# A change to a kernel

A Trainium2 kernel in raw Bass for eight cores. Each change is traced through the code before it is run; then its result is given, and at the end why.

## The inputs

From the reference program:

~~~python
kernel_name = 'mk_macaron_d1_jaxref_1024_a3c2a1'
def setup_inputs(seed: int = 0):
    np.random.seed(seed)
    _w = jnp.asarray
    def _L0_attn_setup():
        import jax, jax.numpy as jnp
        import numpy as np
        import math
        N_HEADS, D_HEAD, D_MODEL = (16, 64, 1024)
        B, S = (4, 2048)
        NEG_MASK = -100000.0
        key = jax.random.key(seed)
        ks = jax.random.split(key, 9)
        bound = math.sqrt(6.0 / (D_MODEL + D_HEAD))
        def w(k):
            return jax.random.uniform(k, (N_HEADS, D_MODEL, D_HEAD), jnp.float32, -bound, bound)
        return {'x': jax.random.normal(ks[0], (B, S, D_MODEL), jnp.float32), 'Q_w': w(ks[1]), 'Q_b': jnp.zeros((N_HEADS, D_HEAD), jnp.float32), 'K_w': w(ks[2]), 'K_b': jnp.zeros((N_HEADS, D_HEAD), jnp.float32), 'V_w': w(ks[3]), 'V_b': jnp.zeros((N_HEADS, D_HEAD), jnp.float32), 'O_w': jax.random.uniform(ks[4], (N_HEADS, D_HEAD, D_MODEL), jnp.float32, -bound, bound), 'O_b': jnp.zeros((D_MODEL,), jnp.float32)}
    _L0_attn_in = _L0_attn_setup()
    def _L0_ffn_setup():
        import jax, jax.numpy as jnp
        import numpy as np
        D_MODEL, D_FF, RANK = (1024, 4096, 256)
        B, S = (4, 4096)
        key = jax.random.key(seed)
        ks = jax.random.split(key, 7)
        return {'x': jax.random.normal(ks[0], (B, S, D_MODEL), dtype=jnp.float32), 'U1': jax.random.normal(ks[1], (D_MODEL, RANK), dtype=jnp.float32) * 0.02, 'V1': jax.random.normal(ks[2], (RANK, D_FF), dtype=jnp.float32) * 0.02, 'b1': jnp.zeros((D_FF,), dtype=jnp.float32), 'U2': jax.random.normal(ks[3], (D_FF, RANK), dtype=jnp.float32) * 0.02, 'V2': jax.random.normal(ks[4], (RANK, D_MODEL), dtype=jnp.float32) * 0.02, 'b2': jnp.zeros((D_MODEL,), dtype=jnp.float32)}
    _L0_ffn_in = _L0_ffn_setup()
    _d = {
        "L0_attn_x": _L0_attn_in["x"],
        "L0_attn_Q_w": _L0_attn_in["Q_w"],
        "L0_attn_Q_b": _L0_attn_in["Q_b"],
        "L0_attn_K_w": _L0_attn_in["K_w"],
        "L0_attn_K_b": _L0_attn_in["K_b"],
        "L0_attn_V_w": _L0_attn_in["V_w"],
        "L0_attn_V_b": _L0_attn_in["V_b"],
        "L0_attn_O_w": _L0_attn_in["O_w"],
        "L0_attn_O_b": _L0_attn_in["O_b"],
        "L0_ffn_U1": _L0_ffn_in["U1"],
        "L0_ffn_V1": _L0_ffn_in["V1"],
        "L0_ffn_b1": _L0_ffn_in["b1"],
        "L0_ffn_U2": _L0_ffn_in["U2"],
        "L0_ffn_V2": _L0_ffn_in["V2"],
        "L0_ffn_b2": _L0_ffn_in["b2"],
    }
    _x0 = _d["L0_attn_x"]
    _d["L0_attn_x"] = jax.random.normal(jax.random.fold_in(jax.random.key(seed), 1), (8, 2048, 1024), dtype=_x0.dtype)
    del _x0
    return _d
~~~

## The kernel

This version passes the check below. Parts that the changes do not touch are left out, as marked.

~~~python
import numpy as np
import ml_dtypes
import concourse.bass as bass
import concourse.mybir as mybir
from concourse.bass_utils import run_bass_kernel_spmd
F32 = mybir.dt.float32
BF16 = mybir.dt.bfloat16
AF = mybir.ActivationFunctionType
OP = mybir.AluOpType
AX = mybir.AxisListType
S = 2048
D = 1024
NM = D // 128
NP = 8
RK = 256
DF = 4096
NF = DF // 128
TC = 512
NCH = S // TC
EPS = 1e-5
KB = 1024
LAG = 3
C_B1, C_B2, C_QB, C_KB, C_OB, NCOL = 0, 32, 40, 48, 56, 64
class Signal:
    def __init__(self, name, step=1):
        self.name, self.step = name, step
        self.sem, self.n, self.value = None, 0, {}
    def begin(self, nc):
        self.sem, self.n = (nc.alloc_semaphore(self.name) if nc else None), 0
    def mark(self, key):
        self.n += self.step
        self.value[key] = self.n
        return self.sem, self.step
    def at(self, key):
        return self.sem, self.value.get(key, 0)
class Counting:
    def same(self, *args, **kw):
        return self
# ... lines 39 to 41 left out
    def __init__(self, e):
        self.e, self.seen = e, {}
    def wait_ge(self, sem, value):
        if value > self.seen.get(id(sem), 0):
            self.seen[id(sem)] = value
            self.e.wait_ge(sem, value)
def build_nc():
    nc = bass.Bass("TRN2", target_bir_lowering=False, dynamic_dma_scratch_size=2048)
    def dram(name, shape, dt=F32, kind="ExternalInput"):
        return nc.dram_tensor(name, shape, dt, kind=kind).ap()
# ... lines 52 to 70 left out
    def region(size):
        o = pos[0]
        pos[0] += size
        assert pos[0] <= 229344, pos[0]
        return o
    def at(name, shape, dt, off):
        return nc.alloc_sbuf_tensor_at(name, [128] + shape, dt, offset=off)
    R_X, R_YB, R_AT = region(64 * KB), region(32 * KB), region(32 * KB)
    R_V, R_QK, R_PT, R_W = region(24 * KB), region(24 * KB), region(8 * KB), region(16 * KB)
    R_SQ, R_RS, R_VAR = region(8 * KB), region(4 * KB), region(4 * KB)
    R_C = region(5 * KB)
    x = at("x", [NCH, NM, TC], F32, R_X)
    yb = at("yb", [NCH, NM, TC], BF16, R_YB)
    attn = at("attn", [NCH, NP, TC], BF16, R_AT)
    sq = at("sq", [NM, TC], BF16, R_SQ)
# ... lines 86 to 89 left out
    cols = at("cols", [NCOL], F32, R_C + 2 * KB)
    small = at("small", [32], F32, R_C + 2 * KB + 256)
    vbr = at("vbr", [512], F32, R_C + 3 * KB)
    ones = cbf[:, 0, :]
    blk2 = cbf[:, 1, :]
    mask = cbf[:, 2:4, :]
    epsc = small[:, 0:1]
# ... lines 97 to 100 left out
    ps = nc.alloc_psum_tensor("ps", [128, 8, 512], F32)
# ... lines 102 to 105 left out
    NST = 6
# ... lines 107 to 110 left out
    sq1 = at("sq1", [NM, TC], BF16, R_W + 8 * KB)
    mean2 = at("mean2", [TC], F32, R_V + 12 * KB)
    xc = at("xc", [2, 2, TC], F32, R_V + 14 * KB)
    V = [at(f"V{i}", [16, 2, 192], BF16, R_V + 12 * KB * i) for i in range(2)]
    QZ = [at(f"QZ{i}", [2, S], BF16, R_QK + 12 * KB * i) for i in range(2)]
    KM = [at(f"KM{i}", [S], BF16, R_QK + 12 * KB * i + 8 * KB) for i in range(2)]
    pt = at("pt", [4, 2, TC], BF16, R_PT)
    wqk = at("wqk", [2, NM, 128], BF16, R_W)
    wvb = at("wvb", [NM, 256], BF16, R_W + 4 * KB)
    wst = at("wst", [2, NM, 128], F32, R_W + 8 * KB)
    nsq_a = at("nsq_a", [4, TC], BF16, R_SQ)
    nsq_b = at("nsq_b", [4, TC], BF16, R_PT)
    LR = [at("LR0", [TC], F32, R_RS + 2 * KB), at("LR1", [TC], F32, R_VAR + 2 * KB)]
# ... lines 124 to 133 left out
    def flat(ap):
        return ap.rearrange("p a b -> p (a b)")
    def tiles(n, c):
        return (yb[:, c] if n < 3 else xb3[c % 2][:, :, :]), (sq1 if n == 1 and c else sq)
    plan = []
    def do(name, *args):
        plan.append((name,) + args)
    bank_n = [0]
    def main_bank():
        bank_n[0] += 1
        return 6 + bank_n[0] % 2
    def side_bank():
        return 6 + (bank_n[0] + 1) % 2
    def qk_units(p, which, ch, q="dve"):
        b = main_bank()
        for k in range(NM):
            do("qk", p, which, ch, k, b, q)
            yield
    def v_units(gr, kt0):
        b = main_bank()
        for u in range(8):
            do("v", gr, kt0, u, b)
            yield
    def o_units(c, m, b=None):
        b = main_bank() if b is None else b
        for k in range(NP):
            do("o", c, m, k, b)
            yield
    def norm_units(p, which, ch):
        do("norm", p, which, ch, side_bank())
        yield
    def bound_units(p):
        do("bound_out", p, side_bank())
        yield
    def mid(p, main, which):
        for u, _ in enumerate(main, 1):
            yield
            if u == 4:
                for w, ch in which:
                    yield from norm_units(p, w, ch)
    def go(units):
        for _ in units:
            pass
    extra = {}
    def put(c, s, name, *args):
        extra.setdefault(NF * c + s, []).append((name,) + args)
    def ffn_steps(n):
        g_end = NCH * NF
        for g in range(g_end + 2):
            if g < g_end:
                do("v1", n, g)
            for name, *args in extra.pop(g, []):
                if name == "go":
                    go(args[0]())
                else:
                    do(name, *args)
            if g >= 2:
                u = g - 2
                if u % NF == 1:
                    do("u2", n, u - 1)
                if u % NF:
                    do("u2", n, u)
        assert not extra
# ... lines 197 to 212 left out
    put(0, 31, "cast_v2")
    for c in range(1, NCH):
        for m in range(8):
            put(c, 3 + (3 * m) // 2, "tile", 1, c - 1, m, (7, 5, 6)[m % 3])
            if m % 2:
                put(c, 3 + (3 * m) // 2, "prep", 2, c - 1, m // 2)
        put(c, 17, "stat", 2, c - 1, 7, 5)
# ... lines 220 to 228 left out
            if i < 2:
                put(c, 26 + (3 * i) // 2, "center", c - 1, i + 2)
    put(1, 9, "keep")
    put(1, 20, "v_ones", 0)
    put(2, 20, "q_zeros", 1)
    put(3, 1, "load_qk", 0, 0)
    put(3, 1, "load_qk", 0, 1)
    put(3, 1, "load_vb", 0)
    put(3, 1, "load_cf")
    for w in range(2):
        put(3, 6 + w, "cast_qk", 0, w)
    for j in range(2):
        put(3, 14, "load_v", 0, j)
        put(3, 20, "cast_v", 0, j)
    for kt in (0, 2):
        put(3, 23, "go", lambda kt=kt: v_units(0, kt))
    for w in range(2):
        put(3, 24, "load_qk", 1, w)
    ffn_steps(1)
    do("q_zeros", 0)
    go(qk_units(0, 0, 0))
    for m in range(NM):
        do("tile", 1, 3, m, (5, 3, 4, 0, 1, 2)[m % 6])
        if m % 2:
            do("prep", 2, 3, m // 2)
    for kt in (4, 6, 8):
        go(v_units(0, kt))
    do("stat", 2, 3, 5, 3)
    for i in range(2):
        do("center", 3, i)
    do("root2")
    go(qk_units(0, 1, 0, "act"))
    go(mid(0, qk_units(0, 0, 1), [(0, 0)]))
    for i in range(4):
        do("scale", 3, i)
        if i < 2:
            do("center", 3, i + 2)
    do("v_ones", 1)
    go(mid(0, qk_units(0, 1, 1, "act"), [(1, 0)]))
    go(mid(0, qk_units(0, 0, 2), [(0, 1)]))
    go(mid(0, qk_units(0, 1, 2, "act"), [(1, 1)]))
    go(mid(0, v_units(0, 10), [(0, 2)]))
    go(mid(0, qk_units(0, 0, 3), [(1, 2)]))
    go(qk_units(0, 1, 3, "act"))
    go(mid(0, v_units(0, 12), [(0, 3)]))
    go(mid(0, v_units(0, 14), [(1, 3)]))
    do("bound", 0)
    go(bound_units(0))
    ORDER = [(0, 0), (1, 0), (0, 1), (1, 1), (2, 0), (2, 1), (3, 0), (3, 1)]
    ORDER7 = [(0, 0), (0, 1), (1, 0), (1, 1), (2, 0), (2, 1), (3, 0), (3, 1)]
    steps = []
# ... lines 280 to 283 left out
    NS = len(steps)
    pair_end = {p: max(i for i in range(NS) if steps[i][0] == p) for p in range(NP)}
    def window(p):
        gr = p // 2 + 1
# ... lines 288 to 293 left out
        def last_norm():
            yield from norms[7]
            do("bound", p + 1)
        side = dict(zip((1, 2, 4, 5, 6, 7, 8) if gr < 4 else (1, 2, 3, 4, 5, 6, 7), norms))
        after = {}
# ... lines 299 to 316 left out
        for n, main in enumerate(mains):
# ... lines 318 to 365 left out
    def pull(upto):
        nonlocal acc
        while acc < upto:
            if next(win, "end") == "end":
                return
            acc += 1
# ... lines 372 to 425 left out
    def signal(name, step=1):
        signals.append(Signal(name, step))
        return signals[-1]
    ld_cb, ld_cf, ld_cols, ld_vb = (signal("ld_" + n, 16) for n in ("cb", "cf", "cols", "vb"))
    ld_x = [[signal(f"ld_x{c}{i}", 16) for i in range(4)] for c in range(NCH)]
    ld_stg = [signal(f"ld_stg{i}", 16) for i in range(NST)]
    ld_wst = [signal(f"ld_wst{i}", 16) for i in range(2)]
    ld_wos = [signal(f"ld_wos{i}", 16) for i in range(3)]
    kept = {n: signal("kept_" + n, 16) for n in ("v1", "u2", "u1", "v2")}
    again = {n: signal("again_" + n, 16) for n in ("v1", "u2", "u1", "v2")}
    stored = signal("stored", 16)
    u1_colsum, mean_mm, square_mm, u1_mm, v1_mm, u2_mm, v2_mm = (signal(n) for n in (
        "u1_colsum", "mean_mm", "square_mm", "u1_mm", "v1_mm", "u2_mm", "v2_mm"))
    qk_mm, v_mm, norm_mm, bound_mm, s_mm, av_mm, o_mm = (signal(n) for n in (
        "qk_mm", "v_mm", "norm_mm", "bound_mm", "s_mm", "av_mm", "o_mm"))
    sq_act, mean_sq, mean_kept, root_ln, root, gelu, qm_act, k_act = (signal(n) for n in (
        "sq_act", "mean_sq", "mean_kept", "root_ln", "root", "gelu", "qm_act", "k_act"))
    bound_ln, bound_root, exped, den_ln, den_inv = (signal(n) for n in (
        "bound_ln", "bound_root", "exped", "den_ln", "den_inv"))
    u1_cast, u1_ready, v1_cast, v2_cast, b2_half = (signal(n) for n in (
        "u1_cast", "u1_ready", "v1_cast", "v2_cast", "b2_half"))
    xb_dve, sq_dve, var_dve, pb_dve, qm_dve, x_add, y_dve = (signal(n) for n in (
        "xb_dve", "sq_dve", "var_dve", "pb_dve", "qm_dve", "x_add", "y_dve"))
    x_centered, qk_dve, nsq_dve, nmax_dve, bound_dve, nbias_dve, v_dve, attn_dve, wo_dve, x_attn = (
        signal(n) for n in ("x_centered", "qk_dve", "nsq_dve", "nmax_dve", "bound_dve", "nbias_dve",
                            "v_dve", "attn_dve", "wo_dve", "x_attn"))
    eps_set, u2_cast, xb_pool, sq_pool, w_cast, ones_set, zeros_set, masked = (signal(n) for n in (
        "eps_set", "u2_cast", "xb_pool", "sq_pool", "w_cast", "ones_set", "zeros_set", "masked"))
    def xb_made(n, c, i):
        return (xb_pool if n == 2 and c == NCH - 1 else xb_dve).at((n, c, i))
    def sq_made(n, c, i):
        if (n, c) == (1, 0) or (n, c) == (2, NCH - 1):
            return sq_act.at((n, c, i))
        return (sq_dve if n == 1 else sq_pool).at((n, c, i))
    def root_made(n, c):
        if n == 1:
            return root.at((1, c - 1) if c else (1, -1))
        if n == 2:
            return root.at((1, c + 1))
        return root.at((3, c))
    def qk_made(p, which, ch):
        return (k_act if which == 1 and p == 0 else qk_dve).at((p, which, ch))
    def pt_made(i):
        return (masked if steps[i][3] >= steps[i][4] - 2 else exped).at(i)
    def sq_before(n, c):
        if n == 1:
            return (1, c - 1) if c > 1 else None
        if n == 2:
            return (2, c - 1) if c else (1, 0)
        return (3, c - 1) if c else None
    STG = [("u1", 0), ("u1", 1)] + [(k, j) for j in range(8) for k in ("v1", "u2")] + [("v2", 0), ("v2", 1)]
    SLOT = {key: n % NST for n, key in enumerate(STG)}
    STG_CAST = {"u1": u1_ready, "v1": v1_cast, "u2": u2_cast, "v2": v2_cast}
    PIECE = {("q", p): (0, wqk[:, 0]) for p in range(NP)} | {("k", p): (1, wqk[:, 1]) for p in range(NP)} | {
        ("v", gr, j): (j, wvb[:, :, 128 * j:128 * (j + 1)]) for gr in range(4) for j in range(2)}
    FFN = {1: (u1b, v1b, u2b, v2b, hb, pb, qm), 3: (u1c, v1c, u2c, v2c, hb2, pb2, qm2)}
    def tensor(e):
        w = Waiter(e)
        freed = {}
        def bank(b):
            if b in freed:
                sig, key = freed[b]
                w.wait_ge(*sig.at(key))
        def sums(n, c, b, src, sig):
            for k in range(NM):
                if sig is mean_mm:
                    w.wait_ge(*xb_made(n, c, k // 2))
                else:
                    w.wait_ge(*sq_made(n, c, k // 2))
                i = e.matmul(ps[:, b, :], ones, src[:, k, :], start=(k == 0), stop=(k == NM - 1))
            i.then_inc(*sig.mark((n, c)))
        def u1_half(n, c, m, b):
            bank(b)
            if n == 1:
                w.wait_ge(*u1_ready.at(1))
            else:
                w.wait_ge(*again["u1"].at(0))
            u1 = FFN[n][0]
            for k in range(NM):
                i = e.matmul(ps[:, b, :], u1[:, k, 128 * m:128 * (m + 1)], tiles(n, c)[0][:, k, :],
                             start=(k == 0), stop=(k == NM - 1))
            i.then_inc(*u1_mm.mark((n, c, m)))
            freed[b] = pb_dve, (n, c, m)
# ... lines 509 to 513 left out
        freed[0] = u1_ready, 1
        def first_sums(i, b, src):
            for k in (2 * i, 2 * i + 1):
                mm = e.matmul(ps[:, b, :], ones, src[:, k, :], start=(k == 0), stop=(k == NM - 1))
            return mm
# ... lines 519 to 535 left out
        freed[5], freed[6] = (mean_sq, (1, 0)), (var_dve, (1, 0))
        freed[7], freed[3] = (pb_dve, (1, 0, 0)), (pb_dve, (1, 0, 1))
        for name, *a in plan:
# ... lines 539 to 590 left out
                bank(b2)
                sums(n, c, b2, tiles(n, c)[1], square_mm)
                freed[b1], freed[b2] = (mean_kept if n == 2 else mean_sq, (n, c)), (var_dve, (n, c))
            elif name == "stat_mean":
                n, c, b = a
                bank(b)
                sums(n, c, b, tiles(n, c)[0], mean_mm)
# ... lines 598 to 615 left out
            elif name == "qk":
                p, which, ch, k, b, q = a
                if k == 0:
                    w.wait_ge(*w_cast.at(("qk"[which], p)))
                    w.wait_ge(*y_dve.at((ch, 3)))
                    bank(b)
                i = e.matmul(ps[:, b, :], wqk[:, which, k, :], yb[:, ch, k, :], start=(k == 0), stop=(k == NM - 1))
                if k == NM - 1:
                    i.then_inc(*qk_mm.mark((p, which, ch)))
                    freed[b] = (k_act if q == "act" else qk_dve), (p, which, ch)
            elif name == "norm":
                p, which, ch, b = a
                w.wait_ge(*nsq_dve.at((p, which, ch)))
# ... lines 629 to 642 left out
            elif name == "v":
                gr, kt0, u, b = a
                if u == 0:
                    w.wait_ge(*w_cast.at(("v", gr, 1)))
                    w.wait_ge(*y_dve.at((kt0 // 4, 3)))
                    bank(b)
                kt = kt0 + u // 4
                o, t = 256 * (u // 4), 128 * (kt % 4)
                for k in (2 * (u % 4), 2 * (u % 4) + 1):
                    i = e.matmul(ps[:, b, o:o + 256], yb[:, kt // 4, k, t:t + 128], wvb[:, k, :],
# ... lines 653 to 703 left out
    def scalar(e):
        w = Waiter(e)
        def mean_square(n, c):
            s = 1 if n == 2 else 0
            w.wait_ge(*mean_mm.at((n, c)))
            if n == 2:
                w.wait_ge(*y_dve.at((c - 1, 3)))
            else:
                w.wait_ge(*pb_dve.at((n, c - 1, 1)))
            e.activation(rstd[:, s, :], ps[:, MEAN_BANK[n, c], :], AF.Square).then_inc(*mean_sq.mark((n, c)))
            if n == 2:
                for key in STG[-NST:]:
                    w.wait_ge(*STG_CAST[key[0]].at(key[1]))
                w.wait_ge(*x_centered.at((c - 1, 3)))
                e.activation(mean2[:, :], ps[:, MEAN_BANK[n, c], :], AF.Copy).then_inc(*mean_kept.mark((n, c)))
        def inverse(lo, hi, key):
            e.activation(var[:, lo:hi, :], var[:, lo:hi, :], AF.Ln, bias=epsc).then_inc(*root_ln.mark(key))
            w.wait_ge(*root_ln.at(key))
            e.activation(rstd[:, lo:hi, :], var[:, lo:hi, :], AF.Exp, scale=-0.5).then_inc(*root.mark(key))
# ... lines 723 to 732 left out
        for name, *a in plan:
# ... lines 734 to 755 left out
            elif name == "prep":
                n, c, i = a
                if (n, c) == (2, NCH - 1):
                    w.wait_ge(*xb_made(n, c, i))
                    w.wait_ge(*square_mm.at(sq_before(n, c)))
                    e.activation(sq[:, 2 * i:2 * i + 2, :], yb[:, c, 2 * i:2 * i + 2, :],
                                 AF.Square).then_inc(*sq_act.mark((n, c, i)))
            elif name == "stat":
                mean_square(a[0], a[1])
            elif name == "stat_mean_sq":
                mean_square(*a)
            elif name == "break1":
# ... lines 768 to 771 left out
                if hi == 2:
                    w.wait_ge(*var_dve.at((2, c - 1)))
                inverse(lo, hi, (1, c))
            elif name == "root2":
                w.wait_ge(*var_dve.at((2, NCH - 1)))
                inverse(1, 2, (1, NCH))
            elif name == "root3":
# ... lines 779 to 784 left out
            elif name == "qk":
                p, which, ch, k, b, q = a
                if k == NM - 1 and q == "act":
                    w.wait_ge(*qk_mm.at((p, which, ch)))
                    w.wait_ge(*zeros_set.at((1, 1)))
                    e.activation(KM[1][:, TC * ch:TC * (ch + 1)], ps[:, b, :], AF.Identity,
                                 bias=cols[:, C_KB + p:C_KB + p + 1]).then_inc(*k_act.mark((p, which, ch)))
            elif name == "bound":
                p = a[0]
                w.wait_ge(*bound_dve.at((p, 2)))
# ... lines 795 to 828 left out
    def vector(e):
        w = Waiter(e)
        def cast_x(n, c, i):
            xb = tiles(n, c)[0]
            e.tensor_copy(xb[:, 2 * i:2 * i + 2, :], x[:, c, 2 * i:2 * i + 2, :]).then_inc(*xb_dve.mark((n, c, i)))
        def variance(n, c):
            s = 1 if n == 2 else 0
            w.wait_ge(*mean_sq.at((n, c)))
            w.wait_ge(*square_mm.at((n, c)))
            e.tensor_tensor(var[:, s, :], ps[:, SQUARE_BANK[n, c], :], rstd[:, s, :],
                            OP.subtract).then_inc(*var_dve.mark((n, c)))
        def scale_p(n, c, m, b):
            w.wait_ge(*u1_mm.at((n, c, m)))
            w.wait_ge(*root_made(n, c))
            if c >= 2:
                w.wait_ge(*v1_mm.at((n, NF * (c - 1) - 1)))
            elif n == 3:
                for j in range(5, 8):
                    w.wait_ge(*wo_dve.at(j))
            e.tensor_tensor(FFN[n][5][:, c % 2, m, :], ps[:, b, :], rstd[:, 0, :],
                            OP.mult).then_inc(*pb_dve.mark((n, c, m)))
# ... lines 850 to 863 left out
        def cast_v1(j):
            w.wait_ge(*ld_stg[SLOT["v1", j]].at(("v1", j)))
            e.tensor_copy(flat(v1b[:, j]), stg[:, SLOT["v1", j], :]).then_inc(*v1_cast.mark(j))
# ... lines 867 to 872 left out
        for name, *a in plan:
# ... lines 874 to 889 left out
                    e.tensor_copy(v2b[:, r, :], stg[:, SLOT["v2", r], :]).then_inc(*v2_cast.mark(r))
# ... lines 891 to 939 left out
            elif name == "scale":
                c, i = a
                w.wait_ge(*root_made(2, c))
                w.wait_ge(*mean_mm.at((2, c)))
                for j in range(4):
                    w.wait_ge(*sq_made(2, c, j))
                w.wait_ge(*x_centered.at((c, i)))
                e.tensor_tensor(yb[:, c, 2 * i:2 * i + 2, :], xc[:, i % 2],
                                rstd[:, 1:2, :].broadcast_to([128, 2, TC]), OP.mult).then_inc(*y_dve.mark((c, i)))
            elif name == "center":
                c, i = a
                w.wait_ge(*x_add.at((1, c, NM - 1)))
                w.wait_ge(*mean_kept.at((2, c)))
                w.wait_ge(*y_dve.at((c, i - 2) if i >= 2 else (c - 1, i + 2)))
                e.tensor_tensor(xc[:, i % 2], x[:, c, 2 * i:2 * i + 2, :],
                                mean2[:, :].unsqueeze(1).broadcast_to([128, 2, TC]),
                                OP.subtract).then_inc(*x_centered.mark((c, i)))
            elif name == "qk":
# ... lines 958 to 963 left out
                if q == "dve":
# ... lines 965 to 975 left out
                    else:
                        i = e.tensor_scalar(KM[s][:, csl], ps[:, b, :], cols[:, C_KB + p:C_KB + p + 1], None, OP.add)
                    i.then_inc(*qk_dve.mark((p, which, ch)))
                w.wait_ge(*qk_made(p, which, ch))
                if NSQ[p, which, ch] < 4:
                    for key in ("v1", "u2", "u1", "v2"):
                        w.wait_ge(*kept[key].at(0))
                else:
                    w.wait_ge(*norm_mm.at(NSQ_KEY[NSQ[p, which, ch] - 4]))
                if which == 0:
                    for h in range(2):
# ... lines 987 to 995 left out
                e.tensor_reduce(nmax[:, j:j + 1], ps[:, b, :], AX.X, OP.max).then_inc(*nmax_dve.mark((p, which, ch)))
            elif name == "bound":
                p = a[0]
                w.wait_ge(*nmax_dve.at((p, 1, 3)))
                e.tensor_reduce(ucol[:, 0:2], nmax.rearrange("p (a b) -> p a b", a=2), AX.X,
                                OP.max).then_inc(*bound_dve.mark((p, 0)))
                w.wait_ge(*bound_dve.at((p, 0)))
                e.scalar_tensor_tensor(ucol[:, 2:3], ucol[:, 0:1], 1e-12, ucol[:, 1:2],
# ... lines 1004 to 1047 left out
    def gpsimd(e):
        w = Waiter(e)
        def cast_u2(j):
            w.wait_ge(*ld_stg[SLOT["u2", j]].at(("u2", j)))
            e.tensor_copy(flat(u2b[:, 4 * j:4 * j + 4, :]), stg[:, SLOT["u2", j], :]).then_inc(*u2_cast.mark(j))
        def cast_weight(key):
            slot, dst = PIECE[key]
            e.tensor_copy(dst, wst[:, slot]).then_inc(*w_cast.mark(key))
        e.memset(epsc, EPS).then_inc(*eps_set.mark(0))
        cast_u2(0)
        for name, *a in plan:
            if name == "cast_w":
                cast_u2(a[0])
            elif name == "prep":
# ... lines 1062 to 1068 left out
                elif n > 1:
# ... lines 1070 to 1072 left out
                    else:
                        for key in NSQ_KEY[-4:]:
                            w.wait_ge(*norm_mm.at(key))
                    e.tensor_tensor(sqn[:, 2 * i:2 * i + 2, :], t, t, OP.mult).then_inc(*sq_pool.mark((n, c, i)))
            elif name == "v_ones":
                for key in STG[-NST:]:
                    w.wait_ge(*STG_CAST[key[0]].at(key[1]))
                if a[0] == 1:
                    w.wait_ge(*y_dve.at((NCH - 1, 3)))
                e.memset(V[a[0]][:, :, :, 64:128], 1.0).then_inc(*ones_set.mark(a[0]))
            elif name == "q_zeros":
                s = a[0]
                if s == 0:
                    w.wait_ge(*u2_mm.at((1, NCH * NF - 1)))
                    w.wait_ge(*gelu.at((1, NCH * NF - 1)))
                    w.wait_ge(*w_cast.at(("v", 0, 1)))
                w.wait_ge(*sq_pool.at((2, s and 1 or 2, 3)))
                for h in range(2):
                    if h:
                        w.wait_ge(*zeros_set.at((s, 0)))
                    e.memset(QZ[s][64 - 64 * h:128 - 64 * h, h, :], 0.0).then_inc(*zeros_set.mark((s, h)))
                w.wait_ge(*zeros_set.at((s, 1)))
            elif name == "cast_qk":
                p, which = a
                key = ("qk"[which], p)
                w.wait_ge(*ld_wst[which].at(key))
                if p:
                    w.wait_ge(*qk_mm.at((p - 1, which, NCH - 1)))
                cast_weight(key)
            elif name == "cast_v":
                gr, j = a
                w.wait_ge(*ld_wst[j].at(("v", gr, j)))
                if gr:
                    w.wait_ge(*v_mm.at((gr - 1, 14)))
                cast_weight(("v", gr, j))
# ... lines 1108 to 1115 left out
    def sync(e):
        w = Waiter(e)
        staged = []
        stood = {}
        def load_x(c, i):
            e.dma_start(x[:, c, 2 * i:2 * i + 2, :], d_x[c, :, 2 * i:2 * i + 2, :]).then_inc(*ld_x[c][i].mark(0))
        def stage(key, src):
            n = len(staged)
            if n >= NST:
                was = STG[n - NST]
                w.wait_ge(*STG_CAST[was[0]].at(was[1]))
            assert STG[n] == key
            staged.append(key)
            e.dma_start(stg[:, n % NST, :], src).then_inc(*ld_stg[n % NST].mark(key))
        def load_w(j):
            stage(("v1", j), flat(d_v1[j]))
            stage(("u2", j), flat(d_u2[j]))
        def load_weight(key, src):
            slot = PIECE[key][0]
            if slot in stood:
                w.wait_ge(*w_cast.at(stood[slot]))
            else:
                w.wait_ge(*square_mm.at((1, NCH - 1)))
            stood[slot] = key
            e.dma_start(wst[:, slot], src).then_inc(*ld_wst[slot].mark(key))
        def load_wo(m):
            if m >= 3:
                w.wait_ge(*wo_dve.at(m - 3))
            w.wait_ge(*av_mm.at(pair_end[5]))
            e.dma_start(wos[:, m % 3], d_wo[m]).then_inc(*ld_wos[m % 3].mark(m))
# ... lines 1146 to 1210 left out
                e.dma_start(d_out[c, :, m, :], x[:, c, m, :]).then_inc(*stored.mark((c, m)))
        w.wait_ge(*stored.at((NCH - 1, NM - 1)))
    MEAN_BANK, SQUARE_BANK = {(1, 0): 5}, {(1, 0): 6}
    NSQ, NSQ_KEY = {}, []
    UNIT = {it: (p, c, h) for p, c, h, r, n, it in steps}
    for name, *a in plan:
        if name == "stat":
            MEAN_BANK[a[0], a[1]], SQUARE_BANK[a[0], a[1]] = a[2], a[3]
        elif name == "stat_mean":
            MEAN_BANK[a[0], a[1]] = a[2]
        elif name == "stat_square":
            SQUARE_BANK[a[0], a[1]] = a[2]
        elif name == "qk" and a[3] == NM - 1:
            NSQ[tuple(a[:3])] = len(NSQ_KEY)
            NSQ_KEY.append(tuple(a[:3]))
    for program in (sync, tensor, scalar, vector, gpsimd):
        program(Counting())
    for s in signals:
        s.begin(nc)
# ... lines 1230 to 1239 left out
    def proj(w):
        w = w.transpose(1, 0, 2).reshape(NM, 128, NP, 128)
        return np.ascontiguousarray(w.transpose(2, 1, 0, 3))
    cols = np.zeros((128, NCOL), np.float32)
# ... lines 1244 to 1257 left out
        u1=c(f("ffn_U1").reshape(2, 4, 128, RK).transpose(0, 2, 1, 3)),
        v1=c(f("ffn_V1").reshape(2, 128, 8, 512).transpose(2, 1, 0, 3)),
        u2=c(f("ffn_U2").reshape(8, 4, 128, RK).transpose(0, 2, 1, 3)),
        v2=c(f("ffn_V2").reshape(2, 128, D)),
        wq=proj(f("attn_Q_w")), wk=proj(f("attn_K_w")), wv=proj(f("attn_V_w")),
        wo=c(f("attn_O_w").reshape(NP, 128, NM, 128).transpose(2, 1, 0, 3)),
        cols=cols, vb=c(f("attn_V_b").reshape(1, D)),
        cbf=cbf.astype(ml_dtypes.bfloat16), cf=cf)
    return [dict(common, x=c(x[b].reshape(NCH, TC, NM, 128).transpose(0, 3, 2, 1))) for b in range(8)]
def kernel(**inputs):
    in_maps = host_inputs(inputs)
    nc = build_nc()
    res = run_bass_kernel_spmd(nc, in_maps, core_ids=list(range(8)))
    out = np.empty((8, S, D), np.float32)
    for b in range(8):
        out[b] = res.results[b]["out"].transpose(0, 3, 2, 1).reshape(S, D)
    return out
~~~

## The check

Each version is built for the chip and then run in the instruction-level simulator with its race detector on. The run must end, and the outputs must be finite and agree with the reference within bounds. A version can fail by a data race, a semaphore race, a deadlock, NaN or inf, wrong values, a read of memory that it has not written, or a refusal by the build. The simulator fills memory that was never written with NaN and refuses most reads of bytes that still belong to an earlier tile.

## Change 1, to the kernel above

~~~diff
--- before.py
+++ after.py
@@ -1,3 +1,4 @@
+from itertools import islice
 import numpy as np
 import ml_dtypes
 import concourse.bass as bass
@@ -111,6 +112,8 @@
     sq1 = at("sq1", [NM, TC], BF16, R_W + 8 * KB)
     mean2 = at("mean2", [TC], F32, R_V + 12 * KB)
     xc = at("xc", [2, 2, TC], F32, R_V + 14 * KB)
+    xcl = at("xcl", [2, 2, TC], F32, R_W + 8 * KB)
+    wst0 = at("wst0", [3, NM, 128], F32, R_V)
     V = [at(f"V{i}", [16, 2, 192], BF16, R_V + 12 * KB * i) for i in range(2)]
     QZ = [at(f"QZ{i}", [2, S], BF16, R_QK + 12 * KB * i) for i in range(2)]
     KM = [at(f"KM{i}", [S], BF16, R_QK + 12 * KB * i + 8 * KB) for i in range(2)]
@@ -144,13 +147,13 @@
         return 6 + bank_n[0] % 2
     def side_bank():
         return 6 + (bank_n[0] + 1) % 2
-    def qk_units(p, which, ch, q="dve"):
-        b = main_bank()
+    def qk_units(p, which, ch, q="dve", b=None):
+        b = main_bank() if b is None else b
         for k in range(NM):
             do("qk", p, which, ch, k, b, q)
             yield
-    def v_units(gr, kt0):
-        b = main_bank()
+    def v_units(gr, kt0, b=None):
+        b = main_bank() if b is None else b
         for u in range(8):
             do("v", gr, kt0, u, b)
             yield
@@ -165,14 +168,8 @@
     def bound_units(p):
         do("bound_out", p, side_bank())
         yield
-    def mid(p, main, which):
-        for u, _ in enumerate(main, 1):
-            yield
-            if u == 4:
-                for w, ch in which:
-                    yield from norm_units(p, w, ch)
-    def go(units):
-        for _ in units:
+    def go(units, n=None):
+        for _ in islice(units, n):
             pass
     extra = {}
     def put(c, s, name, *args):
@@ -184,7 +181,7 @@
                 do("v1", n, g)
             for name, *args in extra.pop(g, []):
                 if name == "go":
-                    go(args[0]())
+                    go(*args)
                 else:
                     do(name, *args)
             if g >= 2:
@@ -213,7 +210,7 @@
     put(0, 31, "cast_v2")
     for c in range(1, NCH):
         for m in range(8):
-            put(c, 3 + (3 * m) // 2, "tile", 1, c - 1, m, (7, 5, 6)[m % 3])
+            put(c, 3 + (3 * m) // 2, "tile", 1, c - 1, m, (7, 5, 6)[m % 3] if c < NCH - 1 else (7, 5)[m % 2])
             if m % 2:
                 put(c, 3 + (3 * m) // 2, "prep", 2, c - 1, m // 2)
         put(c, 17, "stat", 2, c - 1, 7, 5)
@@ -229,51 +226,80 @@
             if i < 2:
                 put(c, 26 + (3 * i) // 2, "center", c - 1, i + 2)
     put(1, 9, "keep")
-    put(1, 20, "v_ones", 0)
+    put(1, 20, "load_vb", 0)
+    put(1, 20, "load_cf")
+    for w in range(2):
+        put(1, 20, "load_qk", 0, w)
+        put(2, 1 + w, "cast_qk", 0, w)
+    for j in range(2):
+        put(1, 20, "load_v", 0, j)
+        put(2, 6 + 3 * j, "cast_v", 0, j)
+    put(2, 14, "v_ones", 0)
     put(2, 20, "q_zeros", 1)
-    put(3, 1, "load_qk", 0, 0)
-    put(3, 1, "load_qk", 0, 1)
-    put(3, 1, "load_vb", 0)
-    put(3, 1, "load_cf")
-    for w in range(2):
-        put(3, 6 + w, "cast_qk", 0, w)
-    for j in range(2):
-        put(3, 14, "load_v", 0, j)
-        put(3, 20, "cast_v", 0, j)
-    for kt in (0, 2):
-        put(3, 23, "go", lambda kt=kt: v_units(0, kt))
-    for w in range(2):
-        put(3, 24, "load_qk", 1, w)
+    def fill(s, n, units, each=2):
+        for k in range(n):
+            put(3, s + k, "go", units, each)
+    fill(1, 4, v_units(0, 0, 6))
+    fill(6, 4, v_units(0, 2, 6))
+    fill(11, 4, qk_units(0, 0, 0, b=6))
+    fill(16, 4, qk_units(0, 1, 0, b=6))
+    put(3, 20, "norm", 0, 0, 0, 5)
+    fill(21, 4, qk_units(0, 0, 1, b=7))
+    put(3, 24, "norm", 0, 1, 0, 5)
+    fill(25, 4, qk_units(0, 1, 1, b=6))
+    put(3, 29, "norm", 0, 0, 1, 5)
+    v4 = v_units(0, 4, 7)
+    fill(32, 1, v4, 4)
+    fill(33, 1, v4, 3)
     ffn_steps(1)
-    do("q_zeros", 0)
-    go(qk_units(0, 0, 0))
+    k2, v6, v8 = qk_units(0, 1, 2, "act", 6), v_units(0, 6, 5), v_units(0, 8, 7)
+    do("warm")
+    go(v4)
+    go(k2, 4)
     for m in range(NM):
-        do("tile", 1, 3, m, (5, 3, 4, 0, 1, 2)[m % 6])
+        do("tile", 1, 3, m, (3, 4, 0)[m % 3])
         if m % 2:
             do("prep", 2, 3, m // 2)
-    for kt in (4, 6, 8):
-        go(v_units(0, kt))
-    do("stat", 2, 3, 5, 3)
-    for i in range(2):
+        if m == 1:
+            go(k2)
+    do("norm", 0, 1, 1, 7)
+    go(v6, 2)
+    for i in range(4):
+        do("last_sum", i, 1, 2)
+        if i < 3:
+            go(v6, 2)
+    do("stat_mean_sq", 2, 3)
+    do("stat_var", 2, 3)
+    for i in range(4):
         do("center", 3, i)
     do("root2")
-    go(qk_units(0, 1, 0, "act"))
-    go(mid(0, qk_units(0, 0, 1), [(0, 0)]))
     for i in range(4):
         do("scale", 3, i)
-        if i < 2:
-            do("center", 3, i + 2)
+    go(v6)
+    go(v8)
+    go(qk_units(0, 0, 2, "act", 6))
+    v10 = v_units(0, 10, 3)
+    q3, k3 = qk_units(0, 0, 3, "act", 4), qk_units(0, 1, 3, "dve", 0)
+    for i in range(4):
+        go(v10, 2)
+        go(q3, 2)
+        go(k3, 2)
+        if i == 0:
+            do("norm", 0, 1, 2, 1)
+        elif i == 2:
+            do("norm", 0, 0, 2, 2)
+    do("q_zeros", 0)
     do("v_ones", 1)
-    go(mid(0, qk_units(0, 1, 1, "act"), [(1, 0)]))
-    go(mid(0, qk_units(0, 0, 2), [(0, 1)]))
-    go(mid(0, qk_units(0, 1, 2, "act"), [(1, 1)]))
-    go(mid(0, v_units(0, 10), [(0, 2)]))
-    go(mid(0, qk_units(0, 0, 3), [(1, 2)]))
-    go(qk_units(0, 1, 3, "act"))
-    go(mid(0, v_units(0, 12), [(0, 3)]))
-    go(mid(0, v_units(0, 14), [(1, 3)]))
+    for w in range(2):
+        do("load_qk", 1, w)
+    go(v_units(0, 12, 6))
+    do("norm", 0, 1, 3, 5)
+    v14 = v_units(0, 14, 7)
+    go(v14, 4)
+    do("norm", 0, 0, 3, 1)
     do("bound", 0)
-    go(bound_units(0))
+    go(v14)
+    do("bound_out", 0, 6)
     ORDER = [(0, 0), (1, 0), (0, 1), (1, 1), (2, 0), (2, 1), (3, 0), (3, 1)]
     ORDER7 = [(0, 0), (0, 1), (1, 0), (1, 1), (2, 0), (2, 1), (3, 0), (3, 1)]
     steps = []
@@ -430,6 +456,7 @@
     ld_x = [[signal(f"ld_x{c}{i}", 16) for i in range(4)] for c in range(NCH)]
     ld_stg = [signal(f"ld_stg{i}", 16) for i in range(NST)]
     ld_wst = [signal(f"ld_wst{i}", 16) for i in range(2)]
+    ld_wst0 = [signal(f"ld_wst0{i}", 16) for i in range(3)]
     ld_wos = [signal(f"ld_wos{i}", 16) for i in range(3)]
     kept = {n: signal("kept_" + n, 16) for n in ("v1", "u2", "u1", "v2")}
     again = {n: signal("again_" + n, 16) for n in ("v1", "u2", "u1", "v2")}
@@ -438,8 +465,8 @@
         "u1_colsum", "mean_mm", "square_mm", "u1_mm", "v1_mm", "u2_mm", "v2_mm"))
     qk_mm, v_mm, norm_mm, bound_mm, s_mm, av_mm, o_mm = (signal(n) for n in (
         "qk_mm", "v_mm", "norm_mm", "bound_mm", "s_mm", "av_mm", "o_mm"))
-    sq_act, mean_sq, mean_kept, root_ln, root, gelu, qm_act, k_act = (signal(n) for n in (
-        "sq_act", "mean_sq", "mean_kept", "root_ln", "root", "gelu", "qm_act", "k_act"))
+    sq_act, mean_sq, mean_kept, root_ln, root, gelu, qm_act, qk_act = (signal(n) for n in (
+        "sq_act", "mean_sq", "mean_kept", "root_ln", "root", "gelu", "qm_act", "qk_act"))
     bound_ln, bound_root, exped, den_ln, den_inv = (signal(n) for n in (
         "bound_ln", "bound_root", "exped", "den_ln", "den_inv"))
     u1_cast, u1_ready, v1_cast, v2_cast, b2_half = (signal(n) for n in (
@@ -449,8 +476,8 @@
     x_centered, qk_dve, nsq_dve, nmax_dve, bound_dve, nbias_dve, v_dve, attn_dve, wo_dve, x_attn = (
         signal(n) for n in ("x_centered", "qk_dve", "nsq_dve", "nmax_dve", "bound_dve", "nbias_dve",
                             "v_dve", "attn_dve", "wo_dve", "x_attn"))
-    eps_set, u2_cast, xb_pool, sq_pool, w_cast, ones_set, zeros_set, masked = (signal(n) for n in (
-        "eps_set", "u2_cast", "xb_pool", "sq_pool", "w_cast", "ones_set", "zeros_set", "masked"))
+    eps_set, u2_cast, xb_pool, sq_pool, w_cast, ones_set, zeros_set, masked, x_centered_pool = (signal(n) for n in (
+        "eps_set", "u2_cast", "xb_pool", "sq_pool", "w_cast", "ones_set", "zeros_set", "masked", "x_centered_pool"))
     def xb_made(n, c, i):
         return (xb_pool if n == 2 and c == NCH - 1 else xb_dve).at((n, c, i))
     def sq_made(n, c, i):
@@ -464,7 +491,11 @@
             return root.at((1, c + 1))
         return root.at((3, c))
     def qk_made(p, which, ch):
-        return (k_act if which == 1 and p == 0 else qk_dve).at((p, which, ch))
+        return (qk_act if BY_ACT[p, which, ch] else qk_dve).at((p, which, ch))
+    def centered(c, i):
+        if c == NCH - 1 and i >= 2:
+            return x_centered_pool.at((c, i)), xcl[:, i - 2]
+        return x_centered.at((c, i)), xc[:, i % 2]
     def pt_made(i):
         return (masked if steps[i][3] >= steps[i][4] - 2 else exped).at(i)
     def sq_before(n, c):
@@ -478,6 +509,11 @@
     STG_CAST = {"u1": u1_ready, "v1": v1_cast, "u2": u2_cast, "v2": v2_cast}
     PIECE = {("q", p): (0, wqk[:, 0]) for p in range(NP)} | {("k", p): (1, wqk[:, 1]) for p in range(NP)} | {
         ("v", gr, j): (j, wvb[:, :, 128 * j:128 * (j + 1)]) for gr in range(4) for j in range(2)}
+    EARLY = {("q", 0): 0, ("k", 0): 1, ("v", 0, 0): 2, ("v", 0, 1): 0}
+    def staged_weight(key):
+        if key in EARLY:
+            return wst0[:, EARLY[key]], ld_wst0[EARLY[key]]
+        return wst[:, PIECE[key][0]], ld_wst[PIECE[key][0]]
     FFN = {1: (u1b, v1b, u2b, v2b, hb, pb, qm), 3: (u1c, v1c, u2c, v2c, hb2, pb2, qm2)}
     def tensor(e):
         w = Waiter(e)
@@ -591,6 +627,23 @@
                 bank(b2)
                 sums(n, c, b2, tiles(n, c)[1], square_mm)
                 freed[b1], freed[b2] = (mean_kept if n == 2 else mean_sq, (n, c)), (var_dve, (n, c))
+            elif name == "last_sum":
+                i, b1, b2 = a
+                key = 2, NCH - 1
+                if i == 0:
+                    bank(b1)
+                    bank(b2)
+                w.wait_ge(*xb_made(*key, i))
+                for k in (2 * i, 2 * i + 1):
+                    mm = e.matmul(ps[:, b1, :], ones, yb[:, NCH - 1, k, :], start=(k == 0), stop=(k == NM - 1))
+                if i == 3:
+                    mm.then_inc(*mean_mm.mark(key))
+                w.wait_ge(*sq_made(*key, i))
+                for k in (2 * i, 2 * i + 1):
+                    mm = e.matmul(ps[:, b2, :], ones, sq[:, k, :], start=(k == 0), stop=(k == NM - 1))
+                if i == 3:
+                    mm.then_inc(*square_mm.mark(key))
+                    freed[b1], freed[b2] = (mean_kept, key), (var_dve, key)
             elif name == "stat_mean":
                 n, c, b = a
                 bank(b)
@@ -617,12 +670,12 @@
                 p, which, ch, k, b, q = a
                 if k == 0:
                     w.wait_ge(*w_cast.at(("qk"[which], p)))
-                    w.wait_ge(*y_dve.at((ch, 3)))
                     bank(b)
+                w.wait_ge(*y_dve.at((ch, k // 2)))
                 i = e.matmul(ps[:, b, :], wqk[:, which, k, :], yb[:, ch, k, :], start=(k == 0), stop=(k == NM - 1))
                 if k == NM - 1:
                     i.then_inc(*qk_mm.mark((p, which, ch)))
-                    freed[b] = (k_act if q == "act" else qk_dve), (p, which, ch)
+                    freed[b] = (qk_act if q == "act" else qk_dve), (p, which, ch)
             elif name == "norm":
                 p, which, ch, b = a
                 w.wait_ge(*nsq_dve.at((p, which, ch)))
@@ -644,8 +697,8 @@
                 gr, kt0, u, b = a
                 if u == 0:
                     w.wait_ge(*w_cast.at(("v", gr, 1)))
-                    w.wait_ge(*y_dve.at((kt0 // 4, 3)))
                     bank(b)
+                w.wait_ge(*y_dve.at((kt0 // 4, u % 4)))
                 kt = kt0 + u // 4
                 o, t = 256 * (u // 4), 128 * (kt % 4)
                 for k in (2 * (u % 4), 2 * (u % 4) + 1):
@@ -756,9 +809,9 @@
             elif name == "prep":
                 n, c, i = a
                 if (n, c) == (2, NCH - 1):
-                    w.wait_ge(*xb_made(n, c, i))
+                    w.wait_ge(*x_add.at((1, c, 2 * i + 1)))
                     w.wait_ge(*square_mm.at(sq_before(n, c)))
-                    e.activation(sq[:, 2 * i:2 * i + 2, :], yb[:, c, 2 * i:2 * i + 2, :],
+                    e.activation(sq[:, 2 * i:2 * i + 2, :], x[:, c, 2 * i:2 * i + 2, :],
                                  AF.Square).then_inc(*sq_act.mark((n, c, i)))
             elif name == "stat":
                 mean_square(a[0], a[1])
@@ -772,6 +825,8 @@
                 if hi == 2:
                     w.wait_ge(*var_dve.at((2, c - 1)))
                 inverse(lo, hi, (1, c))
+            elif name == "warm":
+                e.activation(small[:, 25:26], epsc, AF.Ln)
             elif name == "root2":
                 w.wait_ge(*var_dve.at((2, NCH - 1)))
                 inverse(1, 2, (1, NCH))
@@ -787,8 +842,15 @@
                 if k == NM - 1 and q == "act":
                     w.wait_ge(*qk_mm.at((p, which, ch)))
                     w.wait_ge(*zeros_set.at((1, 1)))
-                    e.activation(KM[1][:, TC * ch:TC * (ch + 1)], ps[:, b, :], AF.Identity,
-                                 bias=cols[:, C_KB + p:C_KB + p + 1]).then_inc(*k_act.mark((p, which, ch)))
+                    csl = slice(TC * ch, TC * (ch + 1))
+                    if which == 0:
+                        for h in range(2):
+                            r = slice(64 * h, 64 * h + 64)
+                            i = e.activation(QZ[1][r, h, csl], ps[r, b, :], AF.Identity,
+                                             bias=cols[r, C_QB + p:C_QB + p + 1])
+                    else:
+                        i = e.activation(KM[1][:, csl], ps[:, b, :], AF.Identity, bias=cols[:, C_KB + p:C_KB + p + 1])
+                    i.then_inc(*qk_act.mark((p, which, ch)))
             elif name == "bound":
                 p = a[0]
                 w.wait_ge(*bound_dve.at((p, 2)))
@@ -943,11 +1005,14 @@
                 w.wait_ge(*mean_mm.at((2, c)))
                 for j in range(4):
                     w.wait_ge(*sq_made(2, c, j))
-                w.wait_ge(*x_centered.at((c, i)))
-                e.tensor_tensor(yb[:, c, 2 * i:2 * i + 2, :], xc[:, i % 2],
+                made, pair = centered(c, i)
+                w.wait_ge(*made)
+                e.tensor_tensor(yb[:, c, 2 * i:2 * i + 2, :], pair,
                                 rstd[:, 1:2, :].broadcast_to([128, 2, TC]), OP.mult).then_inc(*y_dve.mark((c, i)))
             elif name == "center":
                 c, i = a
+                if c == NCH - 1 and i >= 2:
+                    continue
                 w.wait_ge(*x_add.at((1, c, NM - 1)))
                 w.wait_ge(*mean_kept.at((2, c)))
                 w.wait_ge(*y_dve.at((c, i - 2) if i >= 2 else (c - 1, i + 2)))
@@ -978,8 +1043,8 @@
                     i.then_inc(*qk_dve.mark((p, which, ch)))
                 w.wait_ge(*qk_made(p, which, ch))
                 if NSQ[p, which, ch] < 4:
-                    for key in ("v1", "u2", "u1", "v2"):
-                        w.wait_ge(*kept[key].at(0))
+                    w.wait_ge(*kept["u1"].at(0))
+                    w.wait_ge(*u1_mm.at((1, NCH - 1, 1)))
                 else:
                     w.wait_ge(*norm_mm.at(NSQ_KEY[NSQ[p, which, ch] - 4]))
                 if which == 0:
@@ -1051,8 +1116,7 @@
             w.wait_ge(*ld_stg[SLOT["u2", j]].at(("u2", j)))
             e.tensor_copy(flat(u2b[:, 4 * j:4 * j + 4, :]), stg[:, SLOT["u2", j], :]).then_inc(*u2_cast.mark(j))
         def cast_weight(key):
-            slot, dst = PIECE[key]
-            e.tensor_copy(dst, wst[:, slot]).then_inc(*w_cast.mark(key))
+            e.tensor_copy(PIECE[key][1], staged_weight(key)[0]).then_inc(*w_cast.mark(key))
         e.memset(epsc, EPS).then_inc(*eps_set.mark(0))
         cast_u2(0)
         for name, *a in plan:
@@ -1074,10 +1138,19 @@
                         for key in NSQ_KEY[-4:]:
                             w.wait_ge(*norm_mm.at(key))
                     e.tensor_tensor(sqn[:, 2 * i:2 * i + 2, :], t, t, OP.mult).then_inc(*sq_pool.mark((n, c, i)))
+            elif name == "center":
+                c, i = a
+                if c == NCH - 1 and i >= 2:
+                    w.wait_ge(*x_add.at((1, c, NM - 1)))
+                    w.wait_ge(*mean_kept.at((2, c)))
+                    w.wait_ge(*square_mm.at((1, NCH - 1)))
+                    e.tensor_tensor(xcl[:, i - 2], x[:, c, 2 * i:2 * i + 2, :],
+                                    mean2[:, :].unsqueeze(1).broadcast_to([128, 2, TC]),
+                                    OP.subtract).then_inc(*x_centered_pool.mark((c, i)))
             elif name == "v_ones":
-                for key in STG[-NST:]:
-                    w.wait_ge(*STG_CAST[key[0]].at(key[1]))
-                if a[0] == 1:
+                if a[0] == 0:
+                    w.wait_ge(*w_cast.at(("v", 0, 1)))
+                else:
                     w.wait_ge(*y_dve.at((NCH - 1, 3)))
                 e.memset(V[a[0]][:, :, :, 64:128], 1.0).then_inc(*ones_set.mark(a[0]))
             elif name == "q_zeros":
@@ -1085,8 +1158,10 @@
                 if s == 0:
                     w.wait_ge(*u2_mm.at((1, NCH * NF - 1)))
                     w.wait_ge(*gelu.at((1, NCH * NF - 1)))
-                    w.wait_ge(*w_cast.at(("v", 0, 1)))
-                w.wait_ge(*sq_pool.at((2, s and 1 or 2, 3)))
+                    w.wait_ge(*v2_mm.at((1, NCH - 1, NM - 1)))
+                    w.wait_ge(*x_centered_pool.at((NCH - 1, 3)))
+                else:
+                    w.wait_ge(*ones_set.at(0))
                 for h in range(2):
                     if h:
                         w.wait_ge(*zeros_set.at((s, 0)))
@@ -1095,13 +1170,13 @@
             elif name == "cast_qk":
                 p, which = a
                 key = ("qk"[which], p)
-                w.wait_ge(*ld_wst[which].at(key))
+                w.wait_ge(*staged_weight(key)[1].at(key))
                 if p:
                     w.wait_ge(*qk_mm.at((p - 1, which, NCH - 1)))
                 cast_weight(key)
             elif name == "cast_v":
                 gr, j = a
-                w.wait_ge(*ld_wst[j].at(("v", gr, j)))
+                w.wait_ge(*staged_weight(("v", gr, j))[1].at(("v", gr, j)))
                 if gr:
                     w.wait_ge(*v_mm.at((gr - 1, 14)))
                 cast_weight(("v", gr, j))
@@ -1131,13 +1206,16 @@
             stage(("v1", j), flat(d_v1[j]))
             stage(("u2", j), flat(d_u2[j]))
         def load_weight(key, src):
-            slot = PIECE[key][0]
-            if slot in stood:
-                w.wait_ge(*w_cast.at(stood[slot]))
+            dst, loaded = staged_weight(key)
+            if loaded in stood:
+                w.wait_ge(*w_cast.at(stood[loaded]))
+            elif key in EARLY:
+                for was in STG[-NST:]:
+                    w.wait_ge(*STG_CAST[was[0]].at(was[1]))
             else:
-                w.wait_ge(*square_mm.at((1, NCH - 1)))
-            stood[slot] = key
-            e.dma_start(wst[:, slot], src).then_inc(*ld_wst[slot].mark(key))
+                w.wait_ge(*y_dve.at((NCH - 1, 3)))
+            stood[loaded] = key
+            e.dma_start(dst, src).then_inc(*loaded.mark(key))
         def load_wo(m):
             if m >= 3:
                 w.wait_ge(*wo_dve.at(m - 3))
@@ -1211,18 +1289,21 @@
                 e.dma_start(d_out[c, :, m, :], x[:, c, m, :]).then_inc(*stored.mark((c, m)))
         w.wait_ge(*stored.at((NCH - 1, NM - 1)))
     MEAN_BANK, SQUARE_BANK = {(1, 0): 5}, {(1, 0): 6}
-    NSQ, NSQ_KEY = {}, []
+    NSQ, NSQ_KEY, BY_ACT = {}, [], {}
     UNIT = {it: (p, c, h) for p, c, h, r, n, it in steps}
     for name, *a in plan:
         if name == "stat":
             MEAN_BANK[a[0], a[1]], SQUARE_BANK[a[0], a[1]] = a[2], a[3]
         elif name == "stat_mean":
             MEAN_BANK[a[0], a[1]] = a[2]
+        elif name == "last_sum":
+            MEAN_BANK[2, NCH - 1], SQUARE_BANK[2, NCH - 1] = a[1], a[2]
         elif name == "stat_square":
             SQUARE_BANK[a[0], a[1]] = a[2]
         elif name == "qk" and a[3] == NM - 1:
             NSQ[tuple(a[:3])] = len(NSQ_KEY)
             NSQ_KEY.append(tuple(a[:3]))
+            BY_ACT[tuple(a[:3])] = a[5] == "act"
     for program in (sync, tensor, scalar, vector, gpsimd):
         program(Counting())
     for s in signals:
~~~

### Trace

1. Hunks in order.
 - Import `islice`. New tiles `xcl` (8 KiB, R_W+8K, same bytes as `sq1` and `wst`) and `wst0` (12 KiB, R_V, same bytes as V[0]).
 - `qk_units` and `v_units` take a bank. `mid` is removed. `go` takes a count.
 - The tile banks of chunk 3's loop become (7,5).
 - Weights for pair 0 are loaded at (1,20), cast in chunk 2, and consumed in chunk 3 on banks 6 and 7, with norms on bank 5.
 - The tail after `ffn_steps(1)` is rewritten: `warm`, `last_sum` on banks 1 and 2, and norms in a new order.
 - `ld_wst0`, `qk_act` (was `k_act`), `x_centered_pool`, `BY_ACT`, `centered`, `staged_weight` are new.
 - `qk` and `v` matmuls wait `y_dve` per k. The last `prep` on ScalarE reads x. ScalarE may write QZ[1].
 - Waits change for nsq, `v_ones`, `q_zeros`, `load_weight`.

2. Space. No region grows. `wst0` is 3·8·128·4 = 12288 bytes, which ends at R_V+12K. `xcl` is 2·2·512·4 = 8192 bytes, which ends at R_W+16K. Both lie inside their regions.

3. Does a `wst0` load hit staged FFN weights? `load_weight` for an EARLY key waits each of `STG[-NST:]` through `STG_CAST`, and earlier staged pieces were waited when their slots were reused. Slot 0 serves ("q",0), then ("v",0,1): the second load finds `loaded in stood` and waits `w_cast` of ("q",0). That cast sits at (2,1) in gpsimd and depends only on the first load, so there is no cycle. V[0] is then written by `v_ones` 0 after `w_cast.at(("v",0,1))`, the fourth mark, which covers the other three casts. V's values follow the v matmuls, which wait the same mark. That place is ordered.

4. `wqk` and `wvb` are now written in chunk 2. Whatever else may alias R_W+0..8K is in left-out lines, so nothing is concluded there. The same holds for a hidden use of `mid` in the window.

5. `xcl`: gpsimd writes after `square_mm.at((1, NCH - 1))`, so `sq1` has been read. It also waits `mean_kept` and the last `x_add`. `scale` reads it through `centered`, which returns `x_centered_pool` for c=3, i=2 and 3. The vector's `center` skips those by `continue`. The first `wst` load of pair 1 waits `y_dve.at((NCH - 1, 3))`, so both reads of `xcl` are over. Closed by that wait.

6. Statistics of (2,3). `last_sum` waits `xb_made` and `sq_made` per i; the squares come from x after `x_add.at((1, c, 2 * i + 1))`, and that count covers the even tile before it. MEAN_BANK and SQUARE_BANK get 1 and 2 from `a[1], a[2]`. `mean2` is rewritten after `x_centered.at((2, 3))`, a vector mark that exists because the skip is only for c=3. `scale` overwrites yb after `mean_mm` and all squares. Ordered.

7. ScalarE's qk for which=0 makes two activations, with h=0 on partitions 0–63 and h=1 on 64–127, and increments on the second. ScalarE is strict FIFO. `qk_made` now goes by BY_ACT, filled from `a[5] == "act"` before the programs run. Operands are PSUM to SBUF with a [64,1] bias, legal for ScalarE. `warm` writes `small[:, 25:26]`; the naming of the other `small` columns is left out.

8. nsq slots. Order of k=7 in the plan: q0, k0, q1, k1, k2, q2, q3, k3 (in the last loop q3 is pulled before k3). The first four wait `kept["u1"]` and the last `u1_mm`. The fifth, k2, waits the norm of q0 (step 3,20). q2 waits the norm of k0 (3,24), q3 that of q1 (3,29), k3 that of k1, which is issued after the tile loop. Each norm stands before its waiter in the plan, so no deadlock comes from here.

9. Norms and their maxima. The plan now emits, for pair 0: (0,0), (1,0), (0,1), (1,1), (1,2), (0,2), (1,3), (0,3), written (which, ch). The vector runs `e.tensor_reduce(nmax[:, j:j + 1], ps[:, b, :], AX.X, OP.max).then_inc(*nmax_dve.mark((p, which, ch)))` in that order, so `nmax_dve` holds 1 after (0,0), 4 after (1,1), 7 after (1,3) and 8 after (0,3).

10. Is the eighth reduce ordered before its reader? The plan lines are `do("norm", 0, 0, 3, 1)` and directly `do("bound", 0)`. The vector's bound does `w.wait_ge(*nmax_dve.at((p, 1, 3)))`, a value of 7, then `e.tensor_reduce(ucol[:, 0:2], nmax.rearrange(...), ...)`, which reads all eight columns. In the old plan the last norm of pair 0 was (1,3): `[(0, 3)]` with v 12, then `[(1, 3)]` with v 14. There the wait named the final value, 8. Now it names the seventh, and the diff does not touch this block.

11. Could something else order it? Nothing in the plan stands between that norm and `bound`. The reduce's increment ends the norm branch, and the bound branch opens with the wait for 7, which the eighth reduce does not have to meet. So the reduce that writes the nmax column of (0,3) and the reduce that reads all columns are consecutive on VectorE with no wait. The Trainium skill's VectorE page says the DRAIN does not make a same-engine read after write safe: a [P,1] statistic from `tensor_reduce` used by the next op can be read stale without a semaphore. The next line of the same block, `w.wait_ge(*bound_dve.at((p, 0)))`, is just such a same-engine wait. The access is unordered on every schedule.

12. Remaining places. Bank 1 for that norm follows the norm (1,2) on the same bank, and `bank(b)` bookkeeping in the norm branch is left out. The `y_dve` waits per k//2 are monotone over i=0..3 and match the k pairs 2i, 2i+1. `q_zeros` 0 stands after k3 and q3, which write set 1, so set 0 is not disturbed.

13. Weighing. The early weights, `xcl` and the last statistics close. The one certain fault is `nmax`: the wait for `(p, 1, 3)` stopped being the last count once (0,0,3) became the final norm. The race detector is expected to report the write and read of `nmax` before any value could be compared. The forecast is a data race in SBUF.

Verdict before the run: it fails with a data race (chance of passing: 6 in 100).

### Result

The version failed with a data race.

~~~text
RaceCondition: Single-core race (core 0)
READ(small_52) without proper synchronization with prior op WRITE(small_52) which is DVE instruction #171, but this READ is only synchronized with DVE instructions through #170.
Prior Instruction I-8256 : DVE TensorReduce out=[dt.float32@small_52_set+12:[[32, 128], [1, 1]]] in=[dt.float32@ps_set+512:[[4096, 128], [1, 512]]] op=AluOpType.max axis=AxisListType.X  update:S[nmax_dve]++1
Current Instruction I-8258 : DVE TensorReduce out=[dt.float32@small_52_set+17:[[32, 128], [1, 2]]] in=[dt.float32@small_52_set+9:[[32, 128], [4, 2], [1, 4]]] op=AluOpType.max axis=AxisListType.X  update:S[bound_dve]++1
~~~

## Trying a fix

Step 10 found it. I-8256, DVE #171, is the eighth reduce, for (0, 0, 3), at small_52_set+12; I-8258 reads +9 to +16, synchronized through #170. One repair is to make `bound` wait for both (p, 0, 3) and (p, 1, 3), whichever norm comes last.

~~~diff
--- before.py
+++ after.py
@@ -1062,4 +1062,5 @@
             elif name == "bound":
                 p = a[0]
+                w.wait_ge(*nmax_dve.at((p, 0, 3)))
                 w.wait_ge(*nmax_dve.at((p, 1, 3)))
                 e.tensor_reduce(ucol[:, 0:2], nmax.rearrange("p (a b) -> p a b", a=2), AX.X,
~~~

For pair 0 the added wait names 8, the count of the final reduce, so all eight columns are complete; the old wait for 7 then emits nothing through `Waiter`. Both norms precede `bound`, so no deadlock arises, and no space or bank changes. The remaining risk is a second fault behind this one, likely in left-out code: the shortened `kept` waits, the `warm` column or bank release in the norm branch. That risk is moderate. Chance of passing: 77 in 100.

The patched version passed the check.

The run confirms that waiting for both chunk-3 norms closes the `nmax` race, and that no second fault shows in the simulator; the patched version was not run on a chip. The patch cures the fault and gives up no part of the change. The forecast guessed at left-out lines. It also placed "the shortened `kept` waits" and "the `warm` column" there, yet both are printed; what is not fully printed is which other tiles share the bytes concerned.

## Why change 1 failed

A wait for a count covers only the marks up to it in plan order, so a reader of several results that relies on such a wait alone must name the last mark. Before the change the norm of (0, 1, 3) was that last mark, which protected the `bound` reduce. The Trainium skill's VectorE page reports a [P,1] `tensor_reduce` result read stale when the next op took it as its per-partition scalar without a semaphore. Here it is a tensor input, so a chip may read a stale column.

The trace in hindsight. The forecast before the first run was right. Steps 9 to 11 decided it, and they hold.

Step 12 rests on too weak a reason in "`q_zeros` 0 stands after k3 and q3, which write set 1, so set 0 is not disturbed": plan order alone does not order Pool's memset against other engines' use of set 0's bytes. The `q_zeros` block has waits on `u2_mm`, `gelu` and `v2_mm` for that; which tiles share those bytes is left out.

Steps 4, 7 and 12 left hidden aliases, `small` columns and the norm branch's bank bookkeeping open. The patched version passed with that code unchanged, so the simulator accepts those places.

To carry over. When a change reorders the producers of one counter, check every wait that names a single producer as the last one, and also wait for any that may now be marked later.
